# A change to a kernel

A Trainium2 kernel in raw Bass. Each change is traced through the code before it is run; then its result is given, and at the end why.

## The inputs

From the reference program:

~~~python
kernel_name = 'mk_recurrent_d1_jaxref_r2_b293b9'
~~~

The reference program's inputs, by name, type and shape:

~~~text
L0_attn_x: float32 [4, 2048, 512]
L0_attn_Wq: float32 [128, 512]
L0_attn_Wk: float32 [128, 512]
L0_attn_Wv: float32 [128, 512]
L0_attn_Wo: float32 [512, 128]
L0_attn_gate: float32 [1]
L0_attn_M0: float32 [128, 128]
L0_ffn_ln_gamma: float32 [512]
L0_ffn_ln_beta: float32 [512]
L0_ffn_fc1_q: int32 [512, 2048]
L0_ffn_fc1_scales: float32 [4, 2048]
L0_ffn_fc1_bias: float32 [2048]
L0_ffn_fc2_q: int32 [2048, 512]
L0_ffn_fc2_scales: float32 [16, 512]
L0_ffn_fc2_bias: float32 [512]
~~~

## The kernel

This version passes the check below. Parts that the changes do not touch are left out, as marked.

~~~python
from contextlib import ExitStack
import numpy as np
import concourse.bass as bass
from concourse import mybir
F32 = mybir.dt.float32
F16 = mybir.dt.float16
I32 = mybir.dt.int32
ALU = mybir.AluOpType
ACT = mybir.ActivationFunctionType
AX = mybir.AxisListType
P = 128
EPS = 1e-5
DECAY = float(np.float32(0.99))
ZERO_POINT = 128.0
G_SCALE = 1024.0
TOP = 2.0 ** 14
ROW_STEPS = 10
TINY = 1e-30
# ... lines 19 to 22 left out
Y_RING = 6
S_RING = 5
KC, FB, NT = 4, 16, 4
TILE_AT, JOB_AT = (1, 13, 25, 37), (0, 4, 7, 10, 13)
TURN_AT = (51, 54, 56, 59)
# ... lines 28 to 40 stand in the diff
for _i in range(NT):
    for _n, _job in enumerate(("qkv", "qkt", "scores", "read", "wo")):
        SIDE[TILE_AT[_i] + JOB_AT[_n]] = (_job, _i)
    SIDE[TURN_AT[_i]] = ("turn", _i)
def build(nc, x, wqkv, wo, gate, m0, q1, q2, b2, params, out):
    B, S, H = x.shape
    M = m0.shape[0]
    F = q1.shape[1]
    TAU = P // B
    T = NT * P
    STEPS_T = NT * TAU
    NCH = S // STEPS_T
    QKV = 3 * M
# ... lines 54 to 65 left out
        at = side_job(G - lag)
# ... lines 67 to 80 left out
    for G in range(SLOTS):
# ... lines 82 to 86 left out
    JOB_BANK = {G: n % 2 for n, (G, _) in enumerate(JOBS)}
# ... lines 88 to 92 left out
    with ctx:
        def sb(name, shape, dt):
            return ctx.enter_context(nc.sbuf_tensor(name, shape, dt))
        def sem(name):
            return ctx.enter_context(nc.semaphore(name))
        ratio2_dram = nc.dram_tensor("ratio2_dram", [FB, H], F32).ap()
        q1_sb = sb("q1_sb", [P, KC, 4, 2, T], F16)
        w2_sb = sb("w2_sb", [P, FB, 2, H], F16)
        q2_in_sb = w2_sb[:].rearrange("p j t h -> p j (t h)").bitcast(I32)
        wqkv_hi = sb("wqkv_hi", [P, KC, QKV], F16)
        wqkv_lo = sb("wqkv_lo", [P, KC, QKV], F16)
        wo_sb = sb("wo_sb", [P, H], F32)
        par = sb("par", [P, 2 * KC + FB + 2 * FB * KC], F32)
        gamma_c = par[:, 0:KC]
        beta_c = par[:, KC:2 * KC]
        b1_c = par[:, 2 * KC:2 * KC + FB]
        s1_c = par[:, 2 * KC + FB:2 * KC + FB + FB * KC]
# ... lines 110 to 124 stand in the diff
        up_h, up_wqkv, up_q1, up_y, _, up_q2 = (up[:, n:n + 1] for n in range(6))
        mix = sb("mix", [P, 4], F32)
        gamma_s = sb("gamma_s", [P, KC], F32)
        beta_s = sb("beta_s", [P, KC], F32)
        held = sb("held", [P, 2, FB * KC], F32)
# ... lines 130 to 132 left out
        ratio1 = sb("ratio1", [P, (KC - 1) * FB], F32)
        ratio2 = sb("ratio2", [P, FB * KC], F32)
# ... lines 135 to 137 left out
        q1_shift = sb("q1_shift", [P, 1], F32)
        top_q = sb("top_q", [P, 1], F32)
        slow_q = sb("slow_q", [P, 1], I32)
        tau_i = sb("tau_i", [P, 2], I32)
        tau_c = sb("tau_c", [P, 2], F32)
        tau_row = sb("tau_row", [P, P], I32)
# ... lines 144 to 146 left out
        ident = sb("ident", [P, P], F32)
# ... lines 148 to 150 left out
        xt = sb("xt", [P, NT, H], F32)
        x_again = sb("x_again", [P, NT, H], F32)
        g_rows = sb("g_rows", [P, NT, H], F32)
        s_rows = sb("s_rows", [P, S_RING, H], F32)
        g_hi = sb("g_hi", [P, KC, T], F16)
        g_lo = sb("g_lo", [P, KC, T], F16)
        h_full = sb("h_full", [P, 2, T], F32)
        h_split = sb("h_split", [P, 2, 2, KC, T], F16)
        h_hi, h_lo = h_split[:, :, 0], h_split[:, :, 1]
# ... lines 160 to 169 left out
        wide = xz
        q1_in_sb = [v.rearrange("p (k n) -> p k n", k=KC) for v in
                    (y_split[:].rearrange("p s j n -> p (s j n)").bitcast(I32)[:, 0:KC * T],
# ... lines 173 to 178 stand in the diff
        row_z = sb("row_z", [P, 3, 2, NT], F32)
        rs = row_z[:, :, 0, :]
        nmr = row_z[:, :, 1, :]
        gs = sb("gs", [P, 2, NT], F32)
        v2 = sb("v2", [P, 4, NT], F32)
        row_c = sb("row_c", [P, 2, 2, NT], F32)
        blk = [ctx.enter_context(nc.psum_tensor(f"blk{n}", [P, T], F32)) for n in range(2)]
# ... lines 186 to 191 stand in the diff
        q2_in = [sem(f"q2_in{n}") for n in range(4)]
        x_in = sem("x_in")
# ... lines 194 to 202 stand in the diff
        ident_done, tau_made, tau_done, decay_done, in_c_done = (
# ... lines 204 to 212 stand in the diff
        silu_done = sem("silu_done")
# ... lines 214 to 217 left out
        ratio2_made, ratio2_stored = sem("ratio2_made"), sem("ratio2_stored")
# ... lines 219 to 227 left out
        bn_done = sem("bn_done")
# ... lines 229 to 239 stand in the diff
        qkt_done = sem("qkt_done")
# ... lines 241 to 249 left out
        def wait(eng, s, count):
# ... lines 251 to 260 stand in the diff
            return NT * c + (i // 2 if c == NCH - 1 else i) + 1
# ... lines 262 to 264 left out
        def _(sp):
            def load_x(c):
                for b in range(B):
                    sp.dma_start(xt[b * TAU:(b + 1) * TAU, :, :],
                                 x[b, c * STEPS_T:(c + 1) * STEPS_T, :].rearrange("(i t) h -> t i h", t=TAU)
                                 ).then_inc(x_in, 16)
# ... lines 271 to 275 left out
            def store(c, i):
                if by_pool(c, i):
                    sp.wait_ge(out_done, pool_count(c, i))
                else:
                    sp.wait_ge(out_done_odd, odd_count(i))
# ... lines 281 to 285 left out
            sp.dma_start(wqkv_in, wqkv).then_inc(wq_in, 16)
            for n in range(4):
                sp.dma_start(q1_in_sb[n], q1.rearrange("(g p) (n c) -> n p g c", p=P, n=4)[n]
                             ).then_inc(q1_in[n], 16)
# ... lines 290 to 308 stand in the diff
                    if c > 0:
                        store(c - 1, i)
                    if c < NCH:
                        load_again(c, i)
            for n in range(NT):
                sp.wait_ge(out_free[n], 64 * NCH)
        @block.tensor
        def _(pe):
# ... lines 317 to 333 left out
            def turn(c, k, bank):
                if k == 0:
                    g_wait(pe, c)
                for i in range(NT):
                    mm = pe.transpose(bank[:, i * P:(i + 1) * P], g_rows[:, i, k * P:(k + 1) * P], ident[:])
                mm.then_inc(turn_done, 1)
            def run_side(G):
# ... lines 341 to 373 left out
                elif job == "wo":
# ... lines 375 to 377 left out
                    pe.matmul(bank[:], r_t[:], wo_sb[:], start=True, stop=True).then_inc(wo_done, 1)
            def ffn1(J, g, slow):
                c, j = divmod(J, FB)
                if g == 0:
                    wait(pe, silu_done, J - 1)
                else:
                    pe.wait_ge(blk_scaled, FC1_SCALED[J, g - 1])
# ... lines 385 to 391 stand in the diff
                                   a[:, c % 2, g, :], start=(g == 0 and n == 0),
                                   stop=(g == KC - 1 and n == len(terms) - 1), skip_group_check=True)
                mm.then_inc(blk_done, 1)
            def ffn2(J, i, slow):
                c, j = divmod(J, FB)
                if j == 0:
                    wait(pe, z_out, NT * (c - 1) + i + 1)
# ... lines 399 to 405 left out
                terms = [(y_hi, 0), (y_lo, 0)] + ([(y_hi, 1)] if slow else [])
                for n, (y, part) in enumerate(terms):
                    mm = pe.matmul(blk2[:, i, :], y[:, J % Y_RING, rows], w2_sb[:, j, part, :],
# ... lines 409 to 416 stand in the diff
                        ffn2(*at, slow)
# ... lines 418 to 425 stand in the diff
            with pe.If(slow > 0):
                slots(0, 4 * LAG, True)
            with pe.Else():
                slots(0, 4 * LAG, False)
            pe.wait_ge(slow_known, 1)
            slow = pe.value_load(slow_q[0:1, 0:1], min_val=0, max_val=1)
# ... lines 432 to 436 left out
        def _(act):
            act.dma_start(par[:], params).then_inc(par_in, 16)
# ... lines 439 to 451 stand in the diff
            def qkv_copy(c, i, bank):
                act.wait_ge(qkv_done, 4 * c + i + 1)
                act.wait_ge(row_c_done, c + 1)
                wait(act, read_done, 4 * c + i - 1)
                act.activation(qkv[:, i % 2, 0:2 * M], bank[:, 0:2 * M], ACT.Copy, scale=row_c[:, c % 2, 0, i:i + 1]
                               ).then_inc(qkv_out, 1)
                act.activation(qkv[:, i % 2, 2 * M:], bank[:, 2 * M:3 * M], ACT.Copy,
                               scale=row_c[:, c % 2, 1, i:i + 1]).then_inc(qkv_out, 1)
            def qkt_copy(c, i, bank):
                act.wait_ge(qkt_done, 4 * c + i + 1)
                wait(act, read_done, 4 * c + i)
                act.activation(qk_t[:], bank[:, 0:2 * P], ACT.Copy).then_inc(qkt_out, 1)
            def r_copy(c, i, bank):
                act.wait_ge(read_done, 4 * c + i + 1)
                wait(act, wo_done, 4 * c + i)
                act.activation(r_t[:], bank[:, 0:P], ACT.Copy).then_inc(r_out, 1)
            def s_copy(c, i, bank):
                act.wait_ge(wo_done, 4 * c + i + 1)
                n = 4 * c + i
                if c == 0 and i == 0:
# ... lines 472 to 477 stand in the diff
            def rescale(J, g):
# ... lines 479 to 482 left out
            def silu(J):
                j = J % FB
                act.wait_ge(blk_done, FC1_COUNT[J, KC - 1])
                wait(act, y_lo_done, J - 1)
                act.activation(y_full[:, J % 2, :], blk[J % 2][:], ACT.Silu, bias=b1_c[:, j:j + 1],
                               scale=last1[:, j:j + 1]).then_inc(silu_done, 1)
            def gate_silu(c, i):
                if by_pool(c, i):
                    act.wait_ge(z_sum, pool_count(c, i))
# ... lines 492 to 518 stand in the diff
            act.wait_ge(s1_scaled, 1)
            for G in range(SLOTS):
                if at := fc1_step(G):
                    if at[1] < KC - 1:
# ... lines 523 to 528 stand in the diff
                    qkt_copy(*at, side[JOB_BANK[G - QKT_LAG]])
                if at := job_behind(G, R_LAG, "read"):
                    r_copy(*at, side[JOB_BANK[G - R_LAG]])
# ... lines 532 to 540 left out
        def _(dve):
            def stats(c, i):
                if i == 0:
                    dve.wait_ge(x_in, 64 * (c + 1))
# ... lines 545 to 559 stand in the diff
                wait(dve, read_done, 4 * c + i)
                dve.tensor_tensor(s_mask[:], bank[:, 0:P], mask[:], ALU.mult).then_inc(masked, 1)
            def remember(c, i, bank):
                dve.wait_ge(r_out, 4 * c + i + 1)
                wait(dve, mem_done, 4 * c + i)
                dve.scalar_tensor_tensor(mem_t[:], mem_t[:], DECAY_TILE, bank[:, P:2 * P], ALU.mult, ALU.add
                                         ).then_inc(mem_done, 1)
            def y_high(J):
                dve.wait_ge(silu_done, J + 1)
                wait(dve, blk2_done, NT * (J - Y_RING + 1))
# ... lines 570 to 575 left out
            def block2_out(J, i):
# ... lines 577 to 583 left out
                else:
                    wait(dve, out_free[i], 64 * c)
                    dve.scalar_tensor_tensor(z_rows[:, i, :], blk2[:, i, :], unit2[:, 0:1], ratio2_rows[:, j, :],
                                             ALU.mult, ALU.mult).then_inc(z_out, 1)
            def tail_sum(c, i):
                dve.wait_ge(z_out, NT * c + i + 1)
                dve.wait_ge(xz_done, NT * c + i + 1)
                dve.tensor_tensor(z_rows[:, i, :], z_rows[:, i, :], xz[:, i % 2, :], ALU.add).then_inc(z_sum_odd, 1)
            def tail_output(c, i):
                dve.wait_ge(z_silu, NT * c + i + 1)
                dve.wait_ge(s_out, NT * c + i + 1)
                dve.tensor_tensor(z_rows[:, i, :], z_rows[:, i, :], s_rows[:, (NT * c + i) % S_RING, :], ALU.mult
                                  ).then_inc(z_mul_odd, 1)
# ... lines 597 to 609 stand in the diff
                ins.then_inc(dve_link, 1)
                dve.wait_ge(dve_link, links[0])
            def power_of_two(n):
                link(dve.tensor_scalar(pow2[:, n].bitcast(I32), bound[:, n].bitcast(I32), 0x7F800000, None,
# ... lines 614 to 621 stand in the diff
                power_of_two(slice(5, 6))
                dve.tensor_scalar(unit2[:], pow2[:, 5:6], pow2[:, 3:4], 0.5 / (TOP * TOP), ALU.mult, ALU.mult
                                  ).then_inc(q2_scaled, 1)
            def q2_high(n):
                dve.wait_ge(q2_wide, n + 1)
                dve.tensor_copy(w2_sb[:, n, 0, :], wide[:, n % 2, :]).then_inc(q2_hi_done, 1)
            def hold(n, scales, columns, groups):
                link(dve.tensor_scalar(size[:].bitcast(I32), scales.bitcast(I32), 0x7FFFFFFF, None, ALU.bitwise_and))
                by_column = size[:].rearrange("p (g n) -> p n g", g=groups)
                link(dve.tensor_reduce(floor[:, 0:columns], by_column, AX.X, ALU.max))
                link(dve.tensor_scalar(floor[:, 0:columns], floor[:, 0:columns], SCALE_FLOOR, TINY, ALU.mult, ALU.max))
                link(dve.tensor_tensor(under[:].bitcast(I32), scales.bitcast(I32), size[:].bitcast(I32),
                                       ALU.bitwise_xor))
                link(dve.tensor_tensor(size[:].rearrange("p (g n) -> p g n", g=groups),
                                       size[:].rearrange("p (g n) -> p g n", g=groups),
                                       floor[:, 0:columns].unsqueeze(1).to_broadcast([P, groups, columns]), ALU.max))
                link(dve.tensor_tensor(held[:, n, :].bitcast(I32), size[:].bitcast(I32), under[:].bitcast(I32),
                                       ALU.bitwise_or))
            def ratios(n, ratio, columns):
# ... lines 641 to 731 stand in the diff
            link(dve.tensor_scalar(bound[:, 3:4], bound[:, 3:4], TINY, None, ALU.max))
            power_of_two(slice(3, 4))
            for G in range(SLOTS):
                c, e = divmod(G, STEPS)
                ahead = c < NCH - 1
# ... lines 737 to 748 left out
                if (at := finishing(G, ADD_AT)) and not by_pool(*at):
# ... lines 750 to 768 stand in the diff
            def link(ins):
                links[0] += 1
                ins.then_inc(pool_link, 1)
                pool.wait_ge(pool_link, links[0])
            def rows(c):
# ... lines 774 to 792 left out
                pool.tensor_tensor(nmr[:, c % 3, :], t[3], row_const[:, MINUS_ONE, :], ALU.mult
                                   ).then_inc(rows_done, 1)
            def row_scales(c):
                if c == 0:
                    pool.wait_ge(in_c_done, 1)
                for n in range(2):
                    last = pool.tensor_tensor(row_c[:, c % 2, n, :], v2[:, 1, :],
                                              in_c[:, n:n + 1].to_broadcast([P, NT]), ALU.mult)
                last.then_inc(row_c_done, 1)
# ... lines 802 to 827 stand in the diff
                pool.tensor_scalar(wide[:, n % 2, :], q2_in_sb[:, n, :], -ZERO_POINT, up_q2, ALU.add, ALU.mult
# ... lines 829 to 833 left out
            def prepare(c, i):
# ... lines 835 to 837 left out
                if i == 0:
                    pool.wait_ge(rows_done, c + 1)
# ... lines 840 to 846 left out
                pool.tensor_scalar(xz[:, i % 2, :], x_again[:, i, :], rs[:, c % 3, i:i + 1], nmr[:, c % 3, i:i + 1],
                                   ALU.mult, ALU.add).then_inc(xz_scaled, 1)
                pool.wait_ge(xz_scaled, n + 1)
                pool.tensor_tensor(xz[:, i % 2, :], xz[:, i % 2, :], b2_half[:], ALU.add).then_inc(xz_done, 1)
            def add_z(c, i):
                pool.wait_ge(xz_done, NT * c + i + 1)
                pool.wait_ge(z_out, NT * c + i + 1)
                pool.tensor_tensor(z_rows[:, i, :], z_rows[:, i, :], xz[:, i % 2, :], ALU.add).then_inc(z_sum, 1)
            def output(c, i):
# ... lines 856 to 858 left out
                pool.tensor_tensor(z_rows[:, i, :], z_rows[:, i, :], s_rows[:, n % S_RING, :], ALU.mult
                                   ).then_inc(z_mul, 1)
# ... lines 861 to 894 stand in the diff
                c, e = divmod(G, STEPS)
                if G in Q2_AT:
# ... lines 897 to 901 left out
                if (at := finishing(G, ADD_AT)) and by_pool(*at):
# ... lines 903 to 909 stand in the diff
                    normalise(c + 1, NORMALISE_AT.index(e))
                if at := job_behind(G, HSPLIT_LAG, "turn"):
# ... lines 912 to 940 left out
~~~

## The check

Each version is built for the chip and then run in the instruction-level simulator with its race detector on. The run must end, and the outputs must be finite and agree with the reference within bounds. A version can fail by a data race, a semaphore race, a deadlock, NaN or inf, wrong values, a read of memory that it has not written, or a refusal by the build. The simulator fills memory that was never written with NaN and refuses most reads of bytes that still belong to an earlier tile. The race detector takes semaphore waits and drains, with what follows from them, as order. Queue order serves between TensorE's matmuls and transposes, except in the row-tile case below; on another engine it does not order a compute instruction's write after an earlier compute instruction's read, whatever the distance. It also counts as data races, when nothing orders them, two engines on one PSUM bank and 32-partition quadrant, reads included; two matmuls from different row tiles of one tiling mode into one bank and quadrant; and two Pool instructions in which different Q7 cores both read or both write the same 16 partitions, the cores being counted from each operand's start partition. A wait on an engine's compute instruction covers its earlier compute instructions. Most reads of SBUF or PSUM bytes last written under another tensor's name are refused, padding included.

## Change 1, to the kernel above

~~~diff
--- before.py
+++ after.py
@@ -28,13 +28,15 @@
 QKV_LAG, QKT_LAG, R_LAG, S_LAG, GHIGH_LAG, HFULL_LAG = 1, 1, 1, 1, 1, 2
 GATE_AT = (16, 17, 21, 29)
 STATS_AT, MOMENTS_AT = (0, 1, 2, 3), (5, 6)
+FIRST_STATS_AT, FIRST_MOMENTS_AT = (18, 20, 22, 24), (26, 27)
 MASK_LAG, MEM_LAG, GLOW_LAG, YHIGH_LAG, YLOW_LAG = 1, 1, 3, 1, 2
 HSPLIT_LAG = 3
 NORMALISE_AT = (36, 38, 40, 42)
-PREPARE_AT, ROWS_AT = (0, 3, 15, 18), 7
+PREPARE_AT, ROWS_AT, FIRST_ROWS_AT = (0, 3, 15, 18), 7, 28
 ADD_AT, OUT_AT = (13, 14, 17, 20), (18, 22, 26, 30)
-TOP_Q2_AT, Q2_SCALE_AT = (0, 1, 2, 3), 9
-Q2_AT = tuple(10 + 3 * n for n in range(FB))
+Q1_AT = tuple(3 + 3 * n for n in range(FB // 2))
+RATIO2_AT, TOP_Q2_AT, Q2_SCALE_AT = 0, (1, 9, 9), 12
+Q2_AT = tuple(14 + 3 * n for n in range(FB))
 Z_AT = 4 * LAG + 4 * (FB - 1) - STEPS
 TAIL_STEPS = 36
 SIDE = {}
@@ -110,15 +112,19 @@
         s2_c = par[:, 2 * KC + FB + FB * KC:2 * KC + FB + 2 * FB * KC]
         gate_c = sb("gate_c", [P, 2], F32)
         b2_half = sb("b2_half", [P, H], F32)
-        quarter_tops = sb("quarter_tops", [P, 4], F32)
-        tops = sb("tops", [P, 5], F32)
-        all_tops = sb("all_tops", [P, 5], F32)
-        top_q1_part = sb("top_q1_part", [P, 1], F32)
+        OF_PARAMS, OF_WQKV, OF_Q1, OF_Q2 = range(4)
+        tops = sb("tops", [P, 2, 32], F32)
+        top_col = sb("top_col", [32, 4], F32)
+        top_diag = sb("top_diag", [32, 32], F32)
+        ones = sb("ones", [32, P], F32)
+        all_tops = sb("all_tops", [P, 4], F32)
+        top_wqkv = sb("top_wqkv", [P, 1], F32)
         top_q1 = sb("top_q1", [P, 1], F32)
-        top_q2_part = sb("top_q2_part", [P, 1], F32)
         top_q2 = sb("top_q2", [P, 1], F32)
         slow_q1 = sb("slow_q1", [P, 1], I32)
-        q2_quarter_tops = sb("q2_quarter_tops", [P, 4], F32)
+        zero_c = sb("zero_c", [P, 1], F16)
+        minus_point = sb("minus_point", [P, 1], F32)
+        branch_end = sb("branch_end", [P, 1], F32)
         bound = sb("bound", [P, 6], F32)
         pow2 = sb("pow2", [P, 6], F32)
         up = sb("up", [P, 6], F32)
@@ -173,6 +179,7 @@
                      h_split[:, 1].rearrange("p s k n -> p (s k n)").bitcast(I32),
                      z_rows[:].rearrange("p j n -> p (j n)").bitcast(I32),
                      x_again[:].rearrange("p j n -> p (j n)").bitcast(I32))]
+        q2_acc = s_rows[:, 0:2].rearrange("p i h -> p (i h)")
         wqkv_in = s_rows[:, S_RING - 3:S_RING].rearrange("p i h -> p (i h)").rearrange("p (k n) -> p k n", k=KC)
         stat6 = sb("stat6", [P, NT, 6], F32)
         mv = sb("mv", [P, 2, NT, 2], F32)
@@ -186,6 +193,7 @@
         blk2 = ctx.enter_context(nc.psum_tensor("blk2", [P, NT, H], F32))
         side = [ctx.enter_context(nc.psum_tensor(f"side{n}", [P, T], F32)) for n in range(2)]
         first_turn_bank = [blk2[:, k, :] for k in range(KC)]
+        top_bank = [side[0], side[1], side[0], blk2[:, 0, :]]
         par_in, wq_in, wo_in, m_in, gate_in = (
             sem(n) for n in ("par_in", "wq_in", "wo_in", "m_in", "gate_in"))
         q1_in = [sem(f"q1_in{n}") for n in range(4)]
@@ -194,9 +202,11 @@
         x_again_in = [sem(f"x_again_in{n}") for n in range(4)]
         dve_link, pool_link = sem("dve_link"), sem("pool_link")
         gate_done, wo_gated = sem("gate_done"), sem("wo_gated")
-        tops_done, all_tops_done = sem("tops_done"), sem("all_tops_done")
-        top_q1_done, all_top_q1_done = sem("top_q1_done"), sem("all_top_q1_done")
-        q2_quarter, top_q2_done, top_q2_known = sem("q2_quarter"), sem("top_q2_done"), sem("top_q2_known")
+        tops_zero, ones_done = sem("tops_zero"), sem("ones_done")
+        tops_made, tops_turned, diag_made, tops_spread = (
+            sem(n) for n in ("tops_made", "tops_turned", "diag_made", "tops_spread"))
+        q2_acc_link, q2_acc_made = sem("q2_acc_link"), sem("q2_acc_made")
+        wqkv_scale, first_g_hi_done = sem("wqkv_scale"), sem("first_g_hi_done")
         q2_scaled = sem("q2_scaled")
         h_scales, s1_scaled, q1_scale, wqkv_split = (
             sem(n) for n in ("h_scales", "s1_scaled", "q1_scale", "wqkv_split"))
@@ -204,9 +214,10 @@
             sem(n) for n in ("ident_done", "tau_made", "tau_done", "decay_done", "in_c_done"))
         const_done = sem("const_done")
         slow_known = sem("slow_known")
-        q1_wide, q1_hi_done, wqkv_hi_done = sem("q1_wide"), sem("q1_hi_done"), sem("wqkv_hi_done")
+        q1_wide, q1_hi_done, q1_redone = sem("q1_wide"), sem("q1_hi_done"), sem("q1_redone")
+        wqkv_hi_done = sem("wqkv_hi_done")
         q1_low_zero = sem("q1_low_zero")
-        q1_done = [sem(f"q1_done{n}") for n in range(2)]
+        q1_done, q1_ready = sem("q1_done"), sem("q1_ready")
         row_c_done = sem("row_c_done")
         blk_done = sem("blk_done")
         blk_scaled = sem("blk_scaled")
@@ -229,11 +240,11 @@
         mv_done = sem("mv_done")
         rows_step = sem("rows_step")
         rows_done = sem("rows_done")
-        first_g_done, g_done = sem("first_g_done"), sem("g_done")
+        g_done = sem("g_done")
         turn_done = sem("turn_done")
         h_full_done = sem("h_full_done")
         g_lo_done = sem("g_lo_done")
-        first_h_hi_done, h_hi_done = sem("first_h_hi_done"), sem("h_hi_done")
+        h_hi_done = sem("h_hi_done")
         h_done = sem("h_done")
         qkv_done = sem("qkv_done")
         qkv_out = sem("qkv_out")
@@ -251,10 +262,7 @@
             if count > 0:
                 eng.wait_ge(s, count)
         def g_wait(eng, c):
-            if c == 0:
-                eng.wait_ge(first_g_done, NT)
-            else:
-                eng.wait_ge(g_done, NT * c)
+            eng.wait_ge(g_done, NT * (c + 1))
         def by_pool(c, i):
             return not (c == NCH - 1 and i % 2 == 1)
         def pool_count(c, i):
@@ -290,19 +298,21 @@
             sp.dma_start(wo_sb[:], wo).then_inc(wo_in, 16)
             sp.dma_start(mem_t[:], m0).then_inc(m_in, 16)
             sp.dma_start(b2_half[:], b2.partition_broadcast(P)).then_inc(b2_in, 16)
-            sp.wait_ge(ratio2_made, 1)
-            sp.dma_start(ratio2_dram.rearrange("j (p n) -> p j n", n=KC), ratio2[:].rearrange("p (j n) -> p j n", n=KC)).then_inc(ratio2_stored, 16)
             for n in range(4):
                 sp.dma_start(q2_in_sb[:, 4 * n:4 * n + 4, :], q2.rearrange("(n j p) h -> n p j h", n=4, p=P)[n]
                              ).then_inc(q2_in[n], 16)
+            g_wait(sp, 0)
+            load_x(1)
+            sp.wait_ge(ratio2_made, 1)
+            sp.dma_start(ratio2_dram.rearrange("j (p n) -> p j n", n=KC), ratio2[:].rearrange("p (j n) -> p j n", n=KC)).then_inc(ratio2_stored, 16)
             sp.wait_ge(ratio2_stored, 16)
             for n in range(4):
                 sp.dma_start(ratio2_rows[:, 4 * n:4 * n + 4, :], ratio2_dram[4 * n:4 * n + 4, :].partition_broadcast(P)
                              ).then_inc(ratio2_in[n], 16)
-            for n in range(2):
-                sp.wait_ge(q1_done[n], FB // 2)
+            sp.wait_ge(q1_done, FB)
+            sp.wait_ge(q1_ready, 1)
             for c in range(NCH + 1):
-                if c < NCH - 1:
+                if 0 < c < NCH - 1:
                     g_wait(sp, c)
                     load_x(c + 1)
                 for i in range(NT):
@@ -385,7 +395,7 @@
                 if j == 0:
                     pe.wait_ge(h_done, 4 * c + g + 1)
                 if c == 0:
-                    pe.wait_ge(q1_done[g % 2], 2 * (j // 4) + g // 2 + 1)
+                    pe.wait_ge(q1_done, 4 * (j // 4) + g + 1)
                 terms = [(0, h_hi), (0, h_lo)] + ([(1, h_hi)] if slow else [])
                 for n, (w, a) in enumerate(terms):
                     mm = pe.matmul(blk[J % 2][:], q1_sb[:, g, j // 4, w, j % 4 * P:(j % 4 + 1) * P],
@@ -409,8 +419,21 @@
                                    start=(j == 0 and n == 0), stop=(j == FB - 1 and n == len(terms) - 1),
                                    skip_group_check=True)
                 mm.then_inc(blk2_done, 1)
+            def turn_tops(n):
+                pe.wait_ge(tops_made, n + 1)
+                pe.transpose(top_bank[n][0:32, 0:P], tops[:, n % 2, :], ident[:]).then_inc(tops_turned, 1)
+            def spread_tops(n):
+                pe.wait_ge(diag_made, n + 1)
+                pe.matmul(top_bank[n][:, P:P + 32], ones[:], top_diag[:], start=True, stop=True
+                          ).then_inc(tops_spread, 1)
             def slots(first, last, slow):
+                if slow and first == 0:
+                    pe.wait_ge(q1_ready, 1)
                 for G in range(first, last):
+                    if G == Q2_SCALE_AT:
+                        turn_tops(OF_Q2)
+                    if G == Q2_SCALE_AT + 1:
+                        spread_tops(OF_Q2)
                     if at := fc1_step(G):
                         ffn1(*at, slow)
                     if at := fc2_step(G):
@@ -418,8 +441,19 @@
                     if side_job(G):
                         run_side(G)
             pe.wait_ge(ident_done, 2)
-            for k in range(KC):
-                turn(0, k, first_turn_bank[k])
+            pe.wait_ge(ones_done, 1)
+            for n in (OF_PARAMS, OF_WQKV):
+                turn_tops(n)
+                spread_tops(n)
+            for i in range(NT):
+                pe.wait_ge(g_done, i + 1)
+                for k in range(KC):
+                    mm = pe.transpose(first_turn_bank[k][:, i * P:(i + 1) * P], g_rows[:, i, k * P:(k + 1) * P],
+                                      ident[:])
+                    if i == NT - 1:
+                        mm.then_inc(turn_done, 1)
+            turn_tops(OF_Q1)
+            spread_tops(OF_Q1)
             pe.wait_ge(q1_low_zero, 1)
             pe.wait_ge(q1_scale, 1)
             slow = pe.value_load(slow_q1[0:1, 0:1], min_val=0, max_val=1)
@@ -439,13 +473,19 @@
             act.dma_start(gate_c[:, 0:1], gate.partition_broadcast(P)).then_inc(gate_in, 16)
             act.wait_ge(gate_in, 16)
             act.activation(gate_c[:, 1:2], gate_c[:, 0:1], ACT.Sigmoid).then_inc(gate_done, 1)
+            act.wait_ge(const_done, 1)
+            act.activation(q1_sb[:].rearrange("p g q t n -> p (g q) t n")[:, :, 1, :],
+                           zero_c[:].unsqueeze(1).to_broadcast([P, FB, T]), ACT.Copy).then_inc(q1_low_zero, 1)
             def g_high(c, k, bank):
                 act.wait_ge(turn_done, 4 * c + k + 1)
                 wait(act, qkv_done, 4 * c)
-                act.activation(g_hi[:, k, :], bank[:], ACT.Copy)
+                made = act.activation(g_hi[:, k, :], bank[:], ACT.Copy)
+                if c == 0:
+                    made.then_inc(first_g_hi_done, 1)
             def h_whole(c, k, bank):
-                if c == 0 and k == 0:
+                if c == 0:
                     act.wait_ge(h_scales, 1)
+                    act.wait_ge(turn_done, k + 1)
                 wait(act, h_done, 4 * c + k - 1)
                 act.activation(h_full[:, k % 2, :], bank[:], ACT.Identity,
                                bias=beta_s[:, k:k + 1], scale=gamma_s[:, k:k + 1]).then_inc(h_full_done, 1)
@@ -472,6 +512,7 @@
                     act.wait_ge(decay_done, 1)
                 if n < S_RING:
                     act.wait_ge(wqkv_split, 1)
+                    act.wait_ge(tops_made, OF_Q2 + 1)
                 else:
                     act.wait_ge(z_mul, n - S_RING + 1)
                 act.activation(s_rows[:, n % S_RING, :], bank[:], ACT.Copy, scale=powers[:, 0:1]).then_inc(s_out, 1)
@@ -492,27 +533,30 @@
                 else:
                     act.wait_ge(z_sum_odd, odd_count(i))
                 act.activation(z_rows[:, i, :], z_rows[:, i, :], ACT.Silu).then_inc(z_silu, 1)
-            for k in range(KC):
-                g_high(0, k, first_turn_bank[k])
-                h_whole(0, k, first_turn_bank[k])
-            act.activation(wqkv_hi[:], wqkv_in, ACT.Copy, scale=up_wqkv).then_inc(wqkv_hi_done, 1)
-            def q1_pieces(slow):
+            def q1_piece(n, scale, shift):
+                g, quarter = n % 4, n // 4
+                act.wait_ge(q1_in[quarter], 16)
+                act.activation(q1_sb[:, g, quarter, 0, :], q1_in_sb[quarter][:, g, :], ACT.Identity,
+                               bias=shift, scale=scale).then_inc(q1_done, 1)
+            def q1_again():
                 for n in range(FB):
                     g, quarter = n % 4, n // 4
-                    if slow:
-                        if n >= 2:
-                            act.wait_ge(q1_done[n % 2], n // 2)
-                        act.activation(wide[:, n % 2, :], q1_in_sb[quarter][:, g, :], ACT.Identity,
-                                       bias=q1_shift[:, 0:1], scale=up_q1).then_inc(q1_wide, 1)
-                    elif g % 2 == 0:
-                        act.activation(q1_sb[:, g, quarter, 0, :], q1_in_sb[quarter][:, g, :], ACT.Identity,
-                                       bias=q1_shift[:, 0:1], scale=up_q1).then_inc(q1_done[0], 1)
+                    act.wait_ge(q1_in[quarter], 16)
+                    wait(act, q1_redone, n - 1)
+                    act.activation(wide[:, n % 2, :], q1_in_sb[quarter][:, g, :], ACT.Identity,
+                                   bias=q1_shift[:, 0:1], scale=up_q1).then_inc(q1_wide, 1)
+            act.wait_ge(const_done, 2)
+            for n in range(FB // 2):
+                q1_piece(n, 1.0, minus_point[:, 0:1])
+            act.wait_ge(wqkv_scale, 1)
+            act.activation(wqkv_hi[:], wqkv_in, ACT.Copy, scale=up_wqkv).then_inc(wqkv_hi_done, 1)
+            for k in range(KC):
+                h_whole(0, k, first_turn_bank[k])
+                g_high(0, k, first_turn_bank[k])
             act.wait_ge(q1_scale, 1)
             slow = act.value_load(slow_q1[0:1, 0:1], min_val=0, max_val=1)
             with act.If(slow > 0):
-                q1_pieces(True)
-            with act.Else():
-                q1_pieces(False)
+                q1_again()
             act.wait_ge(wo_in, 16)
             act.wait_ge(gate_done, 1)
             act.activation(wo_sb[:], wo_sb[:], ACT.Copy, scale=gate_c[:, 1:2]).then_inc(wo_gated, 1)
@@ -523,6 +567,10 @@
                         rescale(*at)
                     else:
                         silu(at[0])
+                if G in Q1_AT:
+                    if G == Q1_AT[0]:
+                        act.wait_ge(q1_ready, 1)
+                    q1_piece(FB // 2 + Q1_AT.index(G), up_q1, q1_shift[:, 0:1])
                 if at := job_behind(G, QKV_LAG, "qkv"):
                     qkv_copy(*at, side[JOB_BANK[G - QKV_LAG]])
                 if at := job_behind(G, QKT_LAG, "qkt"):
@@ -545,15 +593,10 @@
                 dve.bn_stats(stat6[:, i, :], xt[:, i, :]).then_inc(bn_done, 1)
             def moments(c, i):
                 dve.bn_aggr(mv[:, c % 2, i, :], stat6[:, i, :]).then_inc(mv_done, 1)
-            def first_h_high(k):
-                dve.tensor_copy(h_hi[:, 0, k, :], h_full[:, k % 2, :]).then_inc(first_h_hi_done, 1)
-            def first_normalise(i):
-                if i == 0:
-                    dve.wait_ge(rows_done, 1)
-                dve.tensor_scalar(g_rows[:, i, :], xt[:, i, :], mv[:, 0, i, 0:1],
-                                  gs[:, 0, i:i + 1], ALU.subtract, ALU.mult).then_inc(first_g_done, 1)
             def g_low(c, k, bank):
                 dve.wait_ge(h_full_done, 4 * c + k + 1)
+                if c == 0:
+                    dve.wait_ge(first_g_hi_done, k + 1)
                 dve.tensor_tensor(g_lo[:, k, :], bank[:], g_hi[:, k, :], ALU.subtract).then_inc(g_lo_done, 1)
             def mask_scores(c, i, bank):
                 dve.wait_ge(scores_done, 4 * c + i + 1)
@@ -597,13 +640,6 @@
                 dve.wait_ge(z_mul_odd, odd_count(i))
                 dve.tensor_tensor(z_rows[:, i, :], z_rows[:, i, :], x_again[:, i, :], ALU.add
                                   ).then_inc(out_done_odd, 1)
-            def top_of_q2(n):
-                dve.wait_ge(q2_in[n], 16)
-                dve.tensor_reduce(q2_quarter_tops[:, n:n + 1], q2_in_sb[:, 4 * n:4 * n + 4, :], AX.XY, ALU.max,
-                                  apply_absolute_value=True).then_inc(q2_quarter, 1)
-                if n == 3:
-                    dve.wait_ge(q2_quarter, 4)
-                    dve.tensor_reduce(top_q2_part[:], q2_quarter_tops[:], AX.X, ALU.max).then_inc(top_q2_done, 1)
             links = [0]
             def link(ins):
                 links[0] += 1
@@ -614,8 +650,27 @@
                                        ALU.bitwise_and))
                 link(dve.reciprocal(up[:, n], pow2[:, n]))
                 link(dve.tensor_scalar(up[:, n], up[:, n], TOP, None, ALU.mult))
+            def top(n, at, src, axis=AX.X):
+                return dve.tensor_reduce(tops[:, n % 2, at:at + 1], src, axis, ALU.max, apply_absolute_value=True)
+            def pick(n):
+                dve.wait_ge(tops_turned, n + 1)
+                link(dve.tensor_reduce(top_col[:, n:n + 1], top_bank[n][0:32, 0:P], AX.X, ALU.max))
+                dve.tensor_scalar(top_diag[:], ident[0:32, 0:32], top_col[:, n:n + 1], None, ALU.mult
+                                  ).then_inc(diag_made, 1)
+            def largest(n, to):
+                dve.wait_ge(tops_spread, n + 1)
+                link(dve.tensor_reduce(to, top_bank[n][:, P:P + 4], AX.X, ALU.max))
+            def top_of_q1(n):
+                dve.wait_ge(q1_in[n], 16)
+                return top(OF_Q1, n, q1_in_sb[n], AX.XY)
+            def top_of_q2(n):
+                if n < 2:
+                    dve.wait_ge(q2_in[2 + n], 16)
+                    top(OF_Q2, n, q2_in_sb[:, 8 + 4 * n:12 + 4 * n, :], AX.XY)
+                else:
+                    dve.wait_ge(q2_acc_made, 1)
+                    top(OF_Q2, n, q2_acc).then_inc(tops_made, 1)
             def q2_scale():
-                dve.wait_ge(top_q2_known, 1)
                 link(dve.tensor_scalar(top_q[:], top_q1[:], top_q2[:], None, ALU.max))
                 dve.tensor_scalar(slow_q[:], top_q[:], EXACT_Q, None, ALU.is_gt).then_inc(slow_known, 1)
                 link(dve.tensor_scalar(bound[:, 5:6], top_q2[:], ZERO_POINT, None, ALU.add))
@@ -641,91 +696,84 @@
                 link(dve.reciprocal(under[:, 0:FB * KC - columns], held[:, n, columns:]))
                 link(dve.tensor_tensor(ratio[:, 0:FB * KC - columns], held[:, n, 0:FB * KC - columns], under[:, 0:FB * KC - columns],
                                        ALU.mult))
-            def top(n, src, axis=AX.X):
-                return dve.tensor_reduce(tops[:, n:n + 1], src, axis, ALU.max, apply_absolute_value=True)
             dve.wait_ge(tau_made, 2)
             link(dve.tensor_scalar(tau_i[:, 1:2], tau_i[:, 0:1], TAU - 1, None, ALU.bitwise_and))
             link(dve.tensor_copy(tau_c[:, 0:1], tau_i[:, 1:2]))
             link(dve.tensor_scalar(tau_c[:, 1:2], tau_c[:, 0:1], -1.0, float(TAU - 1), ALU.mult, ALU.add))
             dve.tensor_scalar(mask[:], tau_row[:], tau_c[:, 0:1], 1.0 / DECAY_TILE, ALU.is_gt, ALU.mult
                               ).then_inc(tau_done, 1)
-            def top_of_q1(n):
-                dve.wait_ge(q1_in[n], 16)
-                return dve.tensor_reduce(quarter_tops[:, n:n + 1], q1_in_sb[n], AX.XY, ALU.max,
-                                         apply_absolute_value=True)
+            dve.wait_ge(tops_zero, 1)
             dve.wait_ge(par_in, 16)
-            top(0, gamma_c)
-            top(1, beta_c)
-            top(2, s1_c)
-            top(3, b1_c)
-            hold(1, s2_c, KC, FB)
-            ratios(1, ratio2, KC)
-            dve.tensor_copy(ratio2[:, (FB - 1) * KC:], held[:, 1, (FB - 1) * KC:]).then_inc(ratio2_made, 1)
+            top(OF_PARAMS, 0, gamma_c)
+            top(OF_PARAMS, 1, beta_c)
+            top(OF_PARAMS, 2, s1_c)
+            top(OF_PARAMS, 3, b1_c).then_inc(tops_made, 1)
+            hold(0, s1_c, FB, KC)
+            dve.wait_ge(ident_done, 2)
+            pick(OF_PARAMS)
+            ratios(0, ratio1, FB)
+            dve.wait_ge(tops_spread, OF_PARAMS + 1)
+            link(dve.tensor_copy(all_tops[:], top_bank[OF_PARAMS][:, P:P + 4]))
+            top_gamma, top_beta, top_s1, top_b1 = (all_tops[:, n:n + 1] for n in range(4))
             for i in range(NT):
                 stats(0, i)
             dve.wait_ge(bn_done, NT)
             for i in range(NT):
                 moments(0, i)
-            dve.wait_ge(wq_in, 16)
-            top(4, wqkv_in, AX.XY).then_inc(tops_done, 1)
-            top_of_q1(0)
-            for i in range(NT):
-                first_normalise(i)
-            dve.wait_ge(all_tops_done, 1)
-            top_gamma, top_beta, top_s1, top_b1, top_wqkv = (all_tops[:, n:n + 1] for n in range(5))
-            dve.scalar_tensor_tensor(bound[:, 0:1], top_gamma, float(H) ** 0.5, top_beta, ALU.mult, ALU.add)
-            link(dve.tensor_copy(bound[:, 1:2], top_wqkv))
-            link(dve.tensor_scalar(bound[:, 0:2], bound[:, 0:2], TINY, None, ALU.max))
-            power_of_two(slice(0, 2))
+            link(dve.scalar_tensor_tensor(bound[:, 0:1], top_gamma, float(H) ** 0.5, top_beta, ALU.mult, ALU.add))
+            link(dve.tensor_scalar(bound[:, 0:1], bound[:, 0:1], TINY, None, ALU.max))
+            power_of_two(slice(0, 1))
             dve.tensor_scalar(gamma_s[:], gamma_c, up_h, 1.0 / G_SCALE, ALU.mult, ALU.mult)
             dve.tensor_scalar(beta_s[:], beta_c, up_h, None, ALU.mult).then_inc(h_scales, 1)
+            dve.wait_ge(wq_in, 16)
+            top(OF_WQKV, 0, wqkv_in, AX.XY).then_inc(tops_made, 1)
+            top_of_q1(0)
+            pick(OF_WQKV)
+            largest(OF_WQKV, top_wqkv[:])
+            link(dve.tensor_scalar(bound[:, 1:2], top_wqkv[:], TINY, None, ALU.max))
+            link(dve.tensor_scalar(pow2[:, 1:2].bitcast(I32), bound[:, 1:2].bitcast(I32), 0x7F800000, None,
+                                   ALU.bitwise_and))
+            link(dve.reciprocal(up_wqkv, pow2[:, 1:2]))
+            dve.tensor_scalar(up_wqkv, up_wqkv, TOP, None, ALU.mult).then_inc(wqkv_scale, 1)
+            top_of_q1(1)
             dve.wait_ge(decay_done, 1)
             link(dve.tensor_scalar(mix[:, 3:4], pow2[:, 1:2], 1.0 / (TOP * G_SCALE), None, ALU.mult))
             dve.tensor_scalar(in_c[:, 1:2], powers[:, 1:2], mix[:, 3:4], 1.0 / B, ALU.mult, ALU.mult)
             dve.tensor_copy(in_c[:, 0:1], mix[:, 3:4]).then_inc(in_c_done, 1)
-            for n in range(1, 4):
-                g_low(0, n - 1, first_turn_bank[n - 1])
-                first_h_high(n - 1)
-                last = top_of_q1(n)
-            link(last)
-            dve.tensor_reduce(top_q1_part[:], quarter_tops[:], AX.X, ALU.max).then_inc(top_q1_done, 1)
-            g_low(0, 3, first_turn_bank[3])
-            first_h_high(3)
-            hold(0, s1_c, FB, KC)
-            ratios(0, ratio1, FB)
-            dve.wait_ge(all_top_q1_done, 1)
+            top_of_q1(2)
+            g_low(0, 0, first_turn_bank[0])
+            top_of_q1(3).then_inc(tops_made, 1)
+            g_low(0, 1, first_turn_bank[1])
+            pick(OF_Q1)
+            dve.wait_ge(wqkv_hi_done, 1)
+            dve.scalar_tensor_tensor(wqkv_lo[:].rearrange("p k n -> p (k n)"),
+                                     wqkv_in.rearrange("p k n -> p (k n)"), up_wqkv,
+                                     wqkv_hi[:].rearrange("p k n -> p (k n)"), ALU.mult, ALU.subtract
+                                     ).then_inc(wqkv_split, 1)
+            largest(OF_Q1, top_q1[:])
             dve.tensor_scalar(slow_q1[:, 0:1], top_q1[:], EXACT_Q, None, ALU.is_gt)
-            link(dve.tensor_scalar(bound[:, 2:3], top_q1[:], ZERO_POINT, None, ALU.add))
+            link(dve.tensor_scalar(bound[:, 2:3], top_q1[:], ZERO_POINT, TOP, ALU.add, ALU.max))
             power_of_two(slice(2, 3))
             dve.tensor_scalar(q1_shift[:], up_q1, -ZERO_POINT, None, ALU.mult).then_inc(q1_scale, 1)
             link(dve.tensor_tensor(mix[:, 2:3], pow2[:, 0:1], pow2[:, 2:3], ALU.mult))
             dve.tensor_scalar(last1[:], held[:, 0, (KC - 1) * FB:], mix[:, 2:3], 1.0 / (TOP * TOP),
                               ALU.mult, ALU.mult).then_inc(s1_scaled, 1)
-            def q1_parts(slow):
-                if slow:
-                    dve.wait_ge(q1_low_zero, 1)
+            g_low(0, 2, first_turn_bank[2])
+            g_low(0, 3, first_turn_bank[3])
+            def q1_parts():
+                dve.wait_ge(q1_low_zero, 1)
                 for n in range(FB):
                     g, quarter = n % 4, n // 4
-                    if slow:
-                        dve.wait_ge(q1_wide, n + 1)
-                        dve.tensor_copy(q1_sb[:, g, quarter, 0, :], wide[:, n % 2, :]).then_inc(q1_hi_done, 1)
-                        dve.wait_ge(q1_hi_done, n + 1)
-                        dve.tensor_tensor(q1_sb[:, g, quarter, 1, :], wide[:, n % 2, :],
-                                          q1_sb[:, g, quarter, 0, :], ALU.subtract).then_inc(q1_done[n % 2], 1)
-                    elif g % 2 == 1:
-                        dve.tensor_scalar(q1_sb[:, g, quarter, 0, :], q1_in_sb[quarter][:, g, :], -ZERO_POINT,
-                                          up_q1, ALU.add, ALU.mult).then_inc(q1_done[1], 1)
-                    if n == 3:
-                        dve.wait_ge(wqkv_hi_done, 1)
-                        dve.scalar_tensor_tensor(wqkv_lo[:].rearrange("p k n -> p (k n)"),
-                                                 wqkv_in.rearrange("p k n -> p (k n)"), up_wqkv,
-                                                 wqkv_hi[:].rearrange("p k n -> p (k n)"), ALU.mult, ALU.subtract
-                                                 ).then_inc(wqkv_split, 1)
+                    dve.wait_ge(q1_wide, n + 1)
+                    dve.tensor_copy(q1_sb[:, g, quarter, 0, :], wide[:, n % 2, :]).then_inc(q1_hi_done, 1)
+                    dve.wait_ge(q1_hi_done, n + 1)
+                    dve.tensor_tensor(q1_sb[:, g, quarter, 1, :], wide[:, n % 2, :],
+                                      q1_sb[:, g, quarter, 0, :], ALU.subtract).then_inc(q1_redone, 1)
+                dve.wait_ge(q1_redone, FB)
             slow = dve.value_load(slow_q1[0:1, 0:1], min_val=0, max_val=1)
             with dve.If(slow > 0):
-                q1_parts(True)
-            with dve.Else():
-                q1_parts(False)
+                q1_parts()
+            dve.tensor_copy(branch_end[:], up_q1).then_inc(q1_ready, 1)
             link(dve.tensor_scalar(mix[:, 0:1], top_gamma, top_beta, float(H), ALU.add, ALU.mult))
             link(dve.tensor_tensor(mix[:, 1:2], mix[:, 0:1], bound[:, 2:3], ALU.mult))
             link(dve.tensor_scalar(bound[:, 3:4], mix[:, 1:2], top_s1, top_b1, ALU.mult, ALU.add))
@@ -750,19 +798,28 @@
                     tail_sum(*at)
                 if (at := finishing(G, OUT_AT)) and not by_pool(*at):
                     tail_output(*at)
-                if G in TOP_Q2_AT:
-                    top_of_q2(TOP_Q2_AT.index(G))
+                if G == RATIO2_AT:
+                    hold(1, s2_c, KC, FB)
+                    ratios(1, ratio2, KC)
+                    dve.tensor_copy(ratio2[:, (FB - 1) * KC:], held[:, 1, (FB - 1) * KC:]).then_inc(ratio2_made, 1)
+                for n in range(len(TOP_Q2_AT)):
+                    if G == TOP_Q2_AT[n]:
+                        top_of_q2(n)
                 if G == Q2_SCALE_AT:
+                    pick(OF_Q2)
+                if G == Q2_SCALE_AT + 1:
+                    largest(OF_Q2, top_q2[:])
                     q2_scale()
                 if G - 1 in Q2_AT:
                     q2_high(Q2_AT.index(G - 1))
-                if ahead and e in STATS_AT:
-                    stats(c + 1, STATS_AT.index(e))
-                if ahead and e == MOMENTS_AT[0]:
+                stats_at, moments_at = (STATS_AT, MOMENTS_AT) if c else (FIRST_STATS_AT, FIRST_MOMENTS_AT)
+                if ahead and e in stats_at:
+                    stats(c + 1, stats_at.index(e))
+                if ahead and e == moments_at[0]:
                     dve.wait_ge(bn_done, 4 * (c + 1) + NT)
-                if ahead and e in MOMENTS_AT:
+                if ahead and e in moments_at:
                     for i in (0, 1):
-                        moments(c + 1, 2 * MOMENTS_AT.index(e) + i)
+                        moments(c + 1, 2 * moments_at.index(e) + i)
         @block.gpsimd
         def _(pool):
             links = [0]
@@ -802,26 +859,25 @@
             def normalise(c, i):
                 if i == 0:
                     pool.wait_ge(rows_done, c + 1)
-                    pool.wait_ge(turn_done, 4 * c)
+                    wait(pool, turn_done, 4 * c)
                 pool.tensor_scalar(g_rows[:, i, :], xt[:, i, :], mv[:, c % 2, i, 0:1],
                                    gs[:, c % 2, i:i + 1], ALU.subtract, ALU.mult).then_inc(g_done, 1)
             def h_high(c, k):
                 pool.wait_ge(h_full_done, 4 * c + k + 1)
+                if k == 0 and c == 1:
+                    pool.wait_ge(q1_done, FB // 2)
+                    pool.wait_ge(q1_ready, 1)
                 if k == 0 and c >= 2:
                     pool.wait_ge(blk_done, FC1_COUNT[FB * (c - 1) - 1, KC - 1])
                 pool.tensor_copy(h_hi[:, c % 2, k, :], h_full[:, k % 2, :]).then_inc(h_hi_done, 1)
             def h_low(c, k):
-                if c == 0:
-                    pool.wait_ge(first_h_hi_done, k + 1)
-                else:
-                    pool.wait_ge(h_hi_done, 4 * (c - 1) + k + 1)
+                pool.wait_ge(h_hi_done, 4 * c + k + 1)
                 pool.tensor_tensor(h_lo[:, c % 2, k, :], h_full[:, k % 2, :], h_hi[:, c % 2, k, :], ALU.subtract
                                    ).then_inc(h_done, 1)
             def q2_widen(n):
                 if n == 0:
                     pool.wait_ge(q2_scaled, 1)
-                    for odd in range(2):
-                        pool.wait_ge(q1_done[odd], FB // 2)
+                    pool.wait_ge(q1_ready, 1)
                 if n % 4 == 0:
                     pool.wait_ge(q2_in[n // 4], 16)
                 wait(pool, q2_done, n - 1)
@@ -861,34 +917,37 @@
                 pool.wait_ge(z_mul, pool_count(c, i))
                 pool.tensor_tensor(z_rows[:, i, :], z_rows[:, i, :], x_again[:, i, :], ALU.add
                                    ).then_inc(out_done, 1)
+            pool.memset(zero_c[:], 0.0).then_inc(const_done, 1)
+            pool.memset(minus_point[:], -ZERO_POINT).then_inc(const_done, 1)
+            pool.iota(tau_i[:, 0:1], [[1, 1]], base=0, channel_multiplier=1).then_inc(tau_made, 1)
+            pool.iota(tau_row[:], [[0, B], [1, TAU]], base=0, channel_multiplier=0).then_inc(tau_made, 1)
+            pool.memset(tops[:], 0.0).then_inc(tops_zero, 1)
             link(pool.memset(ident[:], 0.0))
             pool.affine_select(out=ident[:], in_=ident[:], compare_op=ALU.not_equal, fill=1.0, base=0,
                                pattern=[[-1, P]], channel_multiplier=1).then_inc(ident_done, 2)
+            pool.memset(ones[:], 1.0).then_inc(ones_done, 1)
             for at, value in ((EPS_AT, EPS), (MINUS_HALF, -0.5), (HALF, 0.5), (G_SCALE_AT, G_SCALE),
                               (MINUS_ONE, -1.0)):
                 pool.memset(row_const[:, at, :], value).then_inc(const_done, 1)
             pool.memset(decay_c[:], DECAY).then_inc(const_done, 1)
-            pool.iota(tau_i[:, 0:1], [[1, 1]], base=0, channel_multiplier=1).then_inc(tau_made, 1)
-            pool.iota(tau_row[:], [[0, B], [1, TAU]], base=0, channel_multiplier=0).then_inc(tau_made, 1)
-            pool.wait_ge(tau_made, 2)
+            pool.wait_ge(const_done, 8)
             pool.wait_ge(tau_done, 1)
             pool.tensor_tensor(powers[:, 0:2], decay_c[:], tau_c[:], ALU.pow).then_inc(decay_done, 1)
-            pool.wait_ge(const_done, 6)
             rows(0)
-            pool.wait_ge(tops_done, 1)
-            pool.partition_all_reduce(all_tops[:], tops[:], P, bass.bass_isa.ReduceOp.max).then_inc(all_tops_done, 1)
-            pool.memset(q1_sb[:, :, :, 1, :], 0.0).then_inc(q1_low_zero, 1)
-            h_low(0, 0)
+            for i in range(NT):
+                normalise(0, i)
             row_scales(0)
-            h_low(0, 1)
-            h_low(0, 2)
-            pool.wait_ge(top_q1_done, 1)
-            pool.partition_all_reduce(top_q1[:], top_q1_part[:], P, bass.bass_isa.ReduceOp.max
-                                      ).then_inc(all_top_q1_done, 1)
-            h_low(0, 3)
-            pool.wait_ge(top_q2_done, 1)
-            pool.partition_all_reduce(top_q2[:], top_q2_part[:], P, bass.bass_isa.ReduceOp.max
-                                      ).then_inc(top_q2_known, 1)
+            for k in range(KC):
+                h_high(0, k)
+                h_low(0, k)
+            pool.wait_ge(q2_in[0], 16)
+            acc = q2_acc.rearrange("p (j h) -> p j h", j=2)
+            pool.tensor_tensor(acc, q2_in_sb[:, 0:2, :], q2_in_sb[:, 2:4, :], ALU.abs_max).then_inc(q2_acc_link, 1)
+            pool.wait_ge(q2_in[1], 16)
+            for n in (1, 2):
+                pool.wait_ge(q2_acc_link, n)
+                pool.tensor_tensor(acc, acc, q2_in_sb[:, 2 + 2 * n:4 + 2 * n, :], ALU.abs_max
+                                   ).then_inc(q2_acc_link if n == 1 else q2_acc_made, 1)
             pool.wait_ge(b2_in, 16)
             pool.tensor_scalar(b2_half[:], b2_half[:], 0.5, None, ALU.mult).then_inc(b2_halved, 1)
             for G in range(SLOTS):
@@ -903,7 +962,7 @@
                     add_z(*at)
                 if (at := finishing(G, OUT_AT)) and by_pool(*at):
                     output(*at)
-                if c < NCH - 1 and e == ROWS_AT:
+                if c < NCH - 1 and e == (ROWS_AT if c else FIRST_ROWS_AT):
                     rows(c + 1)
                     row_scales(c + 1)
                 if c < NCH - 1 and e in NORMALISE_AT:
~~~

### Trace

1. Hunk by hunk.
 - Constants: first-chunk stats, moments and rows slots; `Q1_AT`=3,6..24; `TOP_Q2_AT`=(1,9,9); `Q2_SCALE_AT`=12; `Q2_AT`=14,17..59.
 - Buffers: `tops[P,2,32]`, `top_col`, `top_diag`, `ones`, `zero_c`, `minus_point`, `branch_end`; view `q2_acc`=`s_rows` 0..1; `top_bank`.
 - Semaphores: the partition_all_reduce chain is replaced by `tops_made`/`tops_turned`/`diag_made`/`tops_spread`; `q1_done` becomes one counter; `q1_ready`, `q1_redone` and others are new; `first_g_done` and `first_h_hi_done` go.
 - SP: q2 loads first, `load_x(1)` early, ratio2 later.
 - PE: tops turned and spread; first turns run tile by tile.
 - ACT: zero fill, eight q1 pieces early and eight in the loop, `h_whole` before `g_high`.
 - DVE: order of the preamble; `max` with `TOP` for q1.
 - Pool: first normalise, `h_high` of chunk 0, `q2_acc`.

2. Does the maximum across partitions come out right? `turn_tops` makes [32,128] from `tops[:, n % 2, :]`, and `pick` reduces it to [32,1] and scales `ident[0:32, 0:32]`. The matmul of `ones[32,128]` with that diagonal puts value j in column P+j on every partition. Half 0 serves PARAMS (columns 0..3) and Q1 (0..3). Half 1 serves WQKV (column 0) and Q2 (0..2). Unused columns hold the Pool memset's zero, and DVE waits `tops_zero`. `largest` reads four columns, all nonnegative. The values are right.

3. Are these small buffers reused too soon? Q1 column 0 is written after `pick(OF_PARAMS)` waited `tops_turned` 1. Q2 column 0 is written at slot 1, after `tops_turned` 2. `top_diag` is rewritten only after `tops_spread` 1, 2 and 3, via the explicit wait and the two `largest` calls. The order holds.

4. PSUM banks: `side[0]`, `side[1]`, `side[0]`, blk2 bank 0. Within one n, the transpose precedes `tops_turned`, DVE's reduce is linked, then `diag_made` admits the matmul. `side[0]` is next written after `tops_made` 3, behind the linked copy to `all_tops`. Side jobs start after `q1_scale`, behind `largest(OF_Q1)`. Within one bank the two row-tile shapes (K=128, K=32) never meet directly, since a DVE step lies between.

5. blk2 bank 0 at slot 12: can ACT or DVE still be reading the first turn? `g_low(0,0)` precedes the reduction that raises `tops_made` to 4, and it waited for `h_full_done` and `first_g_hi_done`. So both ACT reads and the DVE read are finished. ffn2 follows `slow_known`, raised behind `largest(OF_Q2)`. `LAG`'s value is left out; slots 12 and 13 must lie below 4*LAG. If STEPS is 64, `Z_AT` = 4*LAG-4 with `ADD_AT` starting at 13 suits LAG=4, and a first slot of 16.

6. First turns: for i=0..3, PE waits `g_done` i+1 and writes columns i of four banks; only i=3 increments, so `turn_done` k+1 means bank k is complete. ACT runs `h_whole(0,k)`, then `g_high(0,k)`. DVE's `g_low` waits `h_full_done` and `first_g_hi_done` k+1, so DVE and ACT never share a bank. At k=2, ACT waits `h_done` 1, which comes from Pool's `h_low(0,0)`; Pool needs `in_c_done`, which DVE sets before its first `g_low`. No cycle appears.

7. Preamble cycle search. Pool makes tau, ident and ones before waiting `tau_done`. DVE makes `tau_done` before `pick(OF_PARAMS)`. PE needs diag 1 and 2, both ahead of any DVE wait on the turn. Pool's normalise needs only moments. DVE's `pick(OF_Q1)` needs all turns, hence `g_done` 4, available. `q1_scale` comes before `g_low(0,2)`, and ACT reaches its own wait on it after its four turns. The chain ends.

8. q1 pieces 0..7 use scale 1.0 and shift -128 before the scale is known. Is that consistent? `bound` is now max(top+128, 2^14), and masking the exponent gives 2^14 unless the top reaches 2^15-128, so `up_q1` = 1.0 and `q1_shift` = -128. Larger tops would be expected over `EXACT_Q` (its value is left out), where `q1_again` rewrites all sixteen pieces and PE waits `q1_ready`. `last1` uses the same `pow2[:, 2:3]`. The larger bound also enlarges the y bound through `mix[:, 1:2]`; y shrinks by a power of two and its low fp16 half moves toward subnormals. `unit2` carries the compensation from `pow2[:, 3:4]`, and with a hi and lo pair the loss should remain small.

9. q1 timing: piece n has g=n%4, quarter n//4. PE waits 4*(j//4)+g+1: j=0,g=0 needs 1; j=8,g=0 needs 9, made at slot 3; j=15,g=3 needs 16, made at slot 24. Staging: quarter 0 is `y_split`, written after a silu that follows on ACT. Quarter 1 is the parity-1 `h_split`, guarded at c==1 by `q1_done` 8 and `q1_ready`. Quarter 2 is `z_rows`, whose output lies behind late silus. Quarter 3 is `x_again`, with SP waiting `q1_done` 16 and `q1_ready`. Chunk 0 writes parity 0 only.

10. `q2_acc`: blocks 0:2 with 2:4, then 4:6, then 6:8; link 1 and 2 order the in-place steps, and the third raises `q2_acc_made`. DVE covers 8:12 and 12:16. `wqkv_in` is `s_rows` 2..4, disjoint. `s_copy` waits `tops_made` 4 before overwriting 0 and 1. The operands are SBUF, starting at partition 0; the Trainium skill does not say whether Pool takes `abs_max` with an fp32 and an int32 input, which leaves a small doubt of a refusal.

11. xt and statistics: SP waits `g_done` 4 before `load_x(1)`, covering Pool's reads, and through rows and moments DVE's. Each load adds 64 to `x_in`, and the next begins after the earlier wait was met. `stat6` is rewritten behind the same chain. Moments at slots 26 and 27 precede rows at 28. `v2`, read by `row_scales(0)`, is rewritten at 28, after Pool's `q2_scaled` wait at 14. That wait implies PE's slot 12, and so the qkt job at 5 behind `qkv_copy`, which waited `row_c_done`. It is ordered.

12. Smaller items. `const_done` reaches 2+5+1=8, matching its wait; ACT's thresholds 1 and 2 are met in Pool order. `zero_c` broadcasts to [P,16,512], matching the low half. Ratio2 at slot 0 is linked, and SP loads it after q2 with nothing waiting on it earlier. `wide` is shared: `q2_widen` waits `q1_ready`. Extra SBUF is under 1 KiB, and the total cannot be formed from the printed lines.

13. Weighing: no fault was found in the printed lines. The riskiest new access is the Q2 transpose into blk2 bank 0 inside the slot loop, closed by `pe.wait_ge(tops_made, n + 1)` before and `slow_known` after. Residual doubt rests on hidden `LAG` and the mixed-type `abs_max`. The forecast is a pass.

Verdict before the run: it passes the check (chance of passing: 82 in 100).

### Result

The version was refused by the build.

~~~text
AssertionError: tensor_tensor on nc.gpsimd: abs_max with in0 dt.int32, in1 dt.int32 and out dt.float32 has no Pool-engine datapath: with a floating-point out the Pool engine runs only pow, or add, subtract and mult on floating-point inputs (neuron-cc: NCC_IBIR766 "the Pool engine only supports pow/add/subtract/mult for float TensorTensor", or NCC_IXCG966 / NCC_IXCG083 when in0 is a 32- or 64-bit integer); use nc.vector.tensor_tensor
  line 998, in kernel: build(nc, *args, out)
  line 823, in build: @block.gpsimd
  line 945, in _: pool.tensor_tensor(acc, q2_in_sb[:, 0:2, :], q2_in_sb[:, 2:4, :], ALU.abs_max).then_inc(q2_acc_link, 1)
~~~

## Trying a fix

Step 10 only doubted a mixed-type `abs_max`, but the refused instruction has two int32 inputs. It is the first fold of the new q2 accumulator, `pool.tensor_tensor(acc, q2_in_sb[:, 0:2, :], q2_in_sb[:, 2:4, :], ALU.abs_max)`. `q2_in_sb` is an I32 view, and `acc` views the F32 `s_rows`. With a floating-point output, a Pool `tensor_tensor` takes only `pow`, or `add`, `subtract` and `mult` on floating-point inputs, as the message puts it. The two folds in the loop repeat the slip with in0 float32 and in1 int32, so a cast of the first would not cure them. Blocks 0 to 7 need another maximum. Vector already reduces blocks 8 to 15 straight from int32 with absolute values; its third call can cover 0:8 after `q2_in[0]` and `q2_in[1]`, filling the same column of `tops`.

~~~diff
--- before.py
+++ after.py
@@ -180,5 +180,4 @@
                      z_rows[:].rearrange("p j n -> p (j n)").bitcast(I32),
                      x_again[:].rearrange("p j n -> p (j n)").bitcast(I32))]
-        q2_acc = s_rows[:, 0:2].rearrange("p i h -> p (i h)")
         wqkv_in = s_rows[:, S_RING - 3:S_RING].rearrange("p i h -> p (i h)").rearrange("p (k n) -> p k n", k=KC)
         stat6 = sb("stat6", [P, NT, 6], F32)
@@ -206,5 +205,4 @@
         tops_made, tops_turned, diag_made, tops_spread = (
             sem(n) for n in ("tops_made", "tops_turned", "diag_made", "tops_spread"))
-        q2_acc_link, q2_acc_made = sem("q2_acc_link"), sem("q2_acc_made")
         wqkv_scale, first_g_hi_done = sem("wqkv_scale"), sem("first_g_hi_done")
         q2_scaled = sem("q2_scaled")
@@ -669,6 +667,7 @@
                     top(OF_Q2, n, q2_in_sb[:, 8 + 4 * n:12 + 4 * n, :], AX.XY)
                 else:
-                    dve.wait_ge(q2_acc_made, 1)
-                    top(OF_Q2, n, q2_acc).then_inc(tops_made, 1)
+                    for quarter in range(2):
+                        dve.wait_ge(q2_in[quarter], 16)
+                    top(OF_Q2, n, q2_in_sb[:, 0:8, :], AX.XY).then_inc(tops_made, 1)
             def q2_scale():
                 link(dve.tensor_scalar(top_q[:], top_q1[:], top_q2[:], None, ALU.max))
@@ -941,12 +940,4 @@
                 h_high(0, k)
                 h_low(0, k)
-            pool.wait_ge(q2_in[0], 16)
-            acc = q2_acc.rearrange("p (j h) -> p j h", j=2)
-            pool.tensor_tensor(acc, q2_in_sb[:, 0:2, :], q2_in_sb[:, 2:4, :], ALU.abs_max).then_inc(q2_acc_link, 1)
-            pool.wait_ge(q2_in[1], 16)
-            for n in (1, 2):
-                pool.wait_ge(q2_acc_link, n)
-                pool.tensor_tensor(acc, acc, q2_in_sb[:, 2 + 2 * n:4 + 2 * n, :], ALU.abs_max
-                                   ).then_inc(q2_acc_link if n == 1 else q2_acc_made, 1)
             pool.wait_ge(b2_in, 16)
             pool.tensor_scalar(b2_half[:], b2_half[:], 0.5, None, ALU.mult).then_inc(b2_halved, 1)
~~~

All three refused Pool instructions go. Slots 1 and 9 now reduce blocks 8:12, 12:16 and 0:8, and the third reduction still raises `tops_made` to 4. The chain through `tops_turned`, `tops_spread` and `q2_scaled` orders those reads before `w2_sb` is overwritten. The q2 loads wait for nothing later, so no cycle is added. The build stopped at Pool's preamble, so a second refusal, a race in the new order or a wrong guess about `LAG` may still show. Chance of passing: 77 in 100.

The patched version passed the check.

The run confirms that Vector can take the absolute maximum of blocks 0 to 7 from int32, and that no second fault shows; the patched version was not run on a chip. The patch cures the fault and gives up Pool's share of the maximum. The forecast's "All three refused Pool instructions" is wrong: the build refused the first and never reached the other two. The `s_copy` wait `act.wait_ge(tops_made, OF_Q2 + 1)` guarded the removed accumulator. No printed line shows another need for it.

## Why change 1 failed

The deciding rule comes from the build's own message: an operator is legal on Pool only together with the dtypes of its inputs and output. Before the change the maximum of q2 used no Pool `tensor_tensor`: `top_of_q2` formed the whole maximum on Vector, with `tensor_reduce` and `apply_absolute_value=True`, and only the final step across partitions ran on Pool.

On a chip. The build refuses this version, so no program exists and nothing reaches a chip.

The trace in hindsight. Step 10 met the deciding line and let it go. It ordered the accesses and left "a small doubt of a refusal" over an fp32 and an int32 input. That read the dtypes only in part: the first instruction has two int32 inputs and only its output is fp32; the mixed inputs belong to the two loop steps.

The printed code gave the warning. Every visible Pool `tensor_tensor` outside the new accumulation uses add, subtract, mult or pow on floats. An absolute maximum of int32 data into float32 was a new operator and dtype mix for Pool, which made refusal a leading risk.

Step 13 ranked the blk2 transpose as the riskiest access and forecast a pass. The refused build said nothing of the PSUM and semaphore steps. The patched version passed the check with the blk2 transpose and the rest of the new order in place, so the check found no fault in them.

To carry over. When a change moves work to Pool, check each `tensor_tensor` for its operator together with the dtypes of inputs and output, following bitcasts and views to their declarations: by this build's message a floating-point output allows only pow, or add, subtract and mult on floating-point inputs.
